# Scheduling scope of the three attention branches: manual order narrowed to the tensor engine in the two narrow branches and removed from the full-width one

A Trainium2 kernel in Tile, reviewed for correctness before it was run.

## The reference

~~~python
import numpy as np
import jax
import jax.numpy as jnp
def _softmax(x, axis=-1):
    return jax.nn.softmax(x, axis=axis)
def _gelu(x):
    return jax.nn.gelu(x, approximate=True)
def _silu(x):
    return jax.nn.silu(x)
def _sigmoid(x):
    return jax.nn.sigmoid(x)
def _layernorm(x, axis=-1, eps=1e-05):
    m = jnp.mean(x, axis=axis, keepdims=True)
    v = jnp.var(x, axis=axis, keepdims=True)
    return (x - m) / jnp.sqrt(v + eps)
def _scatter_add(tgt, idx, src, axis=0):
    return tgt.at[idx].add(src)
def _segment_sum(src, seg, n):
    return jax.ops.segment_sum(src, seg, n)
kernel_name = 'mk_perceiver_d1_seqx_r8_8ccfed'
def setup_inputs(seed: int=0):
    np.random.seed(seed)
    _w = jnp.asarray
    def _rec_inputs():
        import jax
        import jax.numpy as jnp
        _rk = jax.random.key(seed)
        x = 0.002226 + 0.9996 * jax.random.normal(jax.random.fold_in(_rk, 1), (32, 64, 128), jnp.float32)
        _lenS = 64 - jax.random.randint(jax.random.fold_in(_rk, 7), (32,), 0, max(1, 64 // 4) + 1, jnp.int32)
        _lenS2 = 1601 - jax.random.randint(jax.random.fold_in(_rk, 8), (32,), 0, max(1, 1601 // 4) + 1, jnp.int32)
        _ctx_1024P = jax.random.normal(jax.random.fold_in(_rk, 11), (32, 16, 128), jnp.float32)
        _ctx_1024c = jax.random.dirichlet(jax.random.fold_in(_rk, 511), 0.3 * jnp.ones((16,), jnp.float32), (32, 1601))
        _ctx_1024t = jnp.einsum('bsk,bkd->bsd', _ctx_1024c, _ctx_1024P)
        _ctx_1024t = _ctx_1024t * jax.lax.rsqrt(jnp.mean(jnp.square(_ctx_1024t)) + 1e-12) * 0.953939
        ctx_1024 = -0.000125008 + 0.999885 * (_ctx_1024t + 0.3 * jax.random.normal(jax.random.fold_in(_rk, 611), (32, 1601, 128), jnp.float32))
        _validS = jnp.arange(64)[None, :] < _lenS[:, None]
        _validS2 = jnp.arange(1601)[None, :] < _lenS2[:, None]
        _causal = jnp.tril(jnp.ones((64, 64), dtype=bool))
        mask_BxS2_bk0 = jnp.logical_not(jnp.broadcast_to(_validS2[:, :], (32, 1601)))
        return (x, ctx_1024, mask_BxS2_bk0)
    x, ctx_1024, mask_BxS2_bk0 = _rec_inputs()
    def _L0_xattn_setup():
        import jax, jax.numpy as jnp
        import numpy as np
        DIM = 128
        HEADS = 16
        DIM_HEAD = 64
        INNER = HEADS * DIM_HEAD
        EPS = 1e-05
        def layernorm(t, g, b):
            mu = jnp.mean(t, axis=-1, keepdims=True)
            var = jnp.var(t, axis=-1, keepdims=True)
            return (t - mu) * jax.lax.rsqrt(var + EPS) * g + b
        key = jax.random.key(seed)
        ks = jax.random.split(key, 8)
        b, n, m = (8, 512, 64)
        x = jax.random.normal(ks[0], (b, n, DIM), dtype=jnp.float32)
        latents = jax.random.normal(ks[1], (b, m, DIM), dtype=jnp.float32)
        mask = jax.random.randint(ks[2], (b, n), 0, 2).astype(bool)
        s = 0.02
        Wq = jax.random.normal(ks[3], (DIM, INNER), dtype=jnp.float32) * s
        Wkv = jax.random.normal(ks[4], (DIM, 2 * INNER), dtype=jnp.float32) * s
        Wout = jax.random.normal(ks[5], (INNER, DIM), dtype=jnp.float32) * s
        ln_x_g = jnp.ones((DIM,), jnp.float32)
        ln_x_b = jnp.zeros((DIM,), jnp.float32)
        ln_l_g = jnp.ones((DIM,), jnp.float32)
        ln_l_b = jnp.zeros((DIM,), jnp.float32)
        ln_o_g = jnp.ones((DIM,), jnp.float32)
        ln_o_b = jnp.zeros((DIM,), jnp.float32)
        return {'x': x, 'latents': latents, 'mask': mask, 'ln_x_g': ln_x_g, 'ln_x_b': ln_x_b, 'ln_l_g': ln_l_g, 'ln_l_b': ln_l_b, 'Wq': Wq, 'Wkv': Wkv, 'Wout': Wout, 'ln_o_g': ln_o_g, 'ln_o_b': ln_o_b}
    _L0_xattn_all = _L0_xattn_setup()
    _L0_xattn_in = {k: v for k, v in _L0_xattn_all.items() if k in ('ln_x_g', 'ln_x_b', 'ln_l_g', 'ln_l_b', 'Wq', 'Wkv', 'Wout', 'ln_o_g', 'ln_o_b')}
    del _L0_xattn_all
    def _L0_attn_setup():
        import jax, jax.numpy as jnp
        import numpy as np
        import math
        B, S, HID, H = (2, 256, 128, 16)
        D = HID // H
        def _get_slopes(n):
            start = 2 ** (-2 ** (-(math.log2(n) - 3)))
            return np.array([start * 2 ** (-i) for i in range(n)], dtype=np.float32)
        key = jax.random.key(seed)
        ks = jax.random.split(key, 9)
        sc = 1.0 / math.sqrt(HID)
        return {'x': jax.random.normal(ks[0], (B, S, HID), dtype=jnp.float32), 'Wq': jax.random.normal(ks[1], (HID, HID), dtype=jnp.float32) * sc, 'bq': jnp.zeros((HID,), dtype=jnp.float32), 'Wk': jax.random.normal(ks[2], (HID, HID), dtype=jnp.float32) * sc, 'bk': jnp.zeros((HID,), dtype=jnp.float32), 'Wv': jax.random.normal(ks[3], (HID, HID), dtype=jnp.float32) * sc, 'bv': jnp.zeros((HID,), dtype=jnp.float32), 'Wo': jax.random.normal(ks[4], (HID, HID), dtype=jnp.float32) * sc, 'bo': jnp.zeros((HID,), dtype=jnp.float32), 'slopes': jnp.asarray(_get_slopes(H))}
    _L0_attn_all = _L0_attn_setup()
    _L0_attn_in = {k: v for k, v in _L0_attn_all.items() if k in ('Wq', 'bq', 'Wk', 'bk', 'Wv', 'bv', 'Wo', 'bo', 'slopes')}
    del _L0_attn_all
    def _L0_ffn_setup():
        import jax, jax.numpy as jnp
        import numpy as np
        QMAX = 127.0
        def _ste_round(v):
            return v + jax.lax.stop_gradient(jnp.round(v) - v)
        def _act_fake_quant(x, clip_factor):
            scale = jax.nn.sigmoid(clip_factor) * jnp.max(jnp.abs(x)) / QMAX
            return jnp.clip(_ste_round(x / scale), -QMAX - 1.0, QMAX) * scale
        def _weight_fake_quant(w):
            scale = jnp.max(jnp.abs(w), axis=1, keepdims=True) / QMAX
            return jnp.clip(_ste_round(w / scale), -QMAX - 1.0, QMAX) * scale
        key = jax.random.key(seed)
        k1, k2, k3, k4 = jax.random.split(key, 4)
        B, S, H, I = (8, 1024, 128, 352)
        return {'x': jax.random.normal(k1, (B, S, H), dtype=jnp.float32), 'clip_x': jnp.full((1,), 4.0, dtype=jnp.float32), 'clip_down': jnp.full((1,), 4.0, dtype=jnp.float32), 'w_gate': jax.random.normal(k2, (I, H), dtype=jnp.float32) * 0.02, 'w_up': jax.random.normal(k3, (I, H), dtype=jnp.float32) * 0.02, 'w_down': jax.random.normal(k4, (H, I), dtype=jnp.float32) * 0.02}
    _L0_ffn_all = _L0_ffn_setup()
    _L0_ffn_in = {k: v for k, v in _L0_ffn_all.items() if k in ('clip_x', 'clip_down', 'w_gate', 'w_up', 'w_down')}
    del _L0_ffn_all
    return {'x': x, 'ctx_1024': ctx_1024, 'mask_BxS2_bk0': mask_BxS2_bk0, 'L0_xattn_ln_x_g': _L0_xattn_in['ln_x_g'], 'L0_xattn_ln_x_b': _L0_xattn_in['ln_x_b'], 'L0_xattn_ln_l_g': _L0_xattn_in['ln_l_g'], 'L0_xattn_ln_l_b': _L0_xattn_in['ln_l_b'], 'L0_xattn_Wq': _L0_xattn_in['Wq'], 'L0_xattn_Wkv': _L0_xattn_in['Wkv'], 'L0_xattn_Wout': _L0_xattn_in['Wout'], 'L0_xattn_ln_o_g': _L0_xattn_in['ln_o_g'], 'L0_xattn_ln_o_b': _L0_xattn_in['ln_o_b'], 'L0_attn_Wq': _L0_attn_in['Wq'], 'L0_attn_bq': _L0_attn_in['bq'], 'L0_attn_Wk': _L0_attn_in['Wk'], 'L0_attn_bk': _L0_attn_in['bk'], 'L0_attn_Wv': _L0_attn_in['Wv'], 'L0_attn_bv': _L0_attn_in['bv'], 'L0_attn_Wo': _L0_attn_in['Wo'], 'L0_attn_bo': _L0_attn_in['bo'], 'L0_attn_slopes': _L0_attn_in['slopes'], 'L0_ffn_clip_x': _L0_ffn_in['clip_x'], 'L0_ffn_clip_down': _L0_ffn_in['clip_down'], 'L0_ffn_w_gate': _L0_ffn_in['w_gate'], 'L0_ffn_w_up': _L0_ffn_in['w_up'], 'L0_ffn_w_down': _L0_ffn_in['w_down']}
def reference(x, ctx_1024, mask_BxS2_bk0, L0_xattn_ln_x_g, L0_xattn_ln_x_b, L0_xattn_ln_l_g, L0_xattn_ln_l_b, L0_xattn_Wq, L0_xattn_Wkv, L0_xattn_Wout, L0_xattn_ln_o_g, L0_xattn_ln_o_b, L0_attn_Wq, L0_attn_bq, L0_attn_Wk, L0_attn_bk, L0_attn_Wv, L0_attn_bv, L0_attn_Wo, L0_attn_bo, L0_attn_slopes, L0_ffn_clip_x, L0_ffn_clip_down, L0_ffn_w_gate, L0_ffn_w_up, L0_ffn_w_down):
    import jax
    import jax.numpy as jnp
    def _L0_xattn_ref(x, latents, mask, ln_x_g, ln_x_b, ln_l_g, ln_l_b, Wq, Wkv, Wout, ln_o_g, ln_o_b):
        import jax, jax.numpy as jnp
        import numpy as np
        DIM = 128
        HEADS = 16
        DIM_HEAD = 64
        INNER = HEADS * DIM_HEAD
        EPS = 1e-05
        def layernorm(t, g, b):
            mu = jnp.mean(t, axis=-1, keepdims=True)
            var = jnp.var(t, axis=-1, keepdims=True)
            return (t - mu) * jax.lax.rsqrt(var + EPS) * g + b
        b, n, _ = x.shape
        m = latents.shape[1]
        scale = DIM_HEAD ** (-0.5)
        xn = layernorm(x, ln_x_g, ln_x_b)
        ln = layernorm(latents, ln_l_g, ln_l_b)
        q = ln @ Wq
        kv_input = jnp.concatenate((xn, ln), axis=1)
        kv = kv_input @ Wkv
        k, v = jnp.split(kv, 2, axis=-1)
        def heads(t):
            return t.reshape(t.shape[0], t.shape[1], HEADS, DIM_HEAD).transpose(0, 2, 1, 3)
        q, k, v = (heads(q) * scale, heads(k), heads(v))
        sim = jnp.einsum('bhid,bhjd->bhij', q, k)
        mask_full = jnp.concatenate((mask, jnp.ones((b, m), dtype=bool)), axis=1)
        max_neg = -jnp.finfo(sim.dtype).max
        sim = jnp.where(mask_full[:, None, None, :], sim, max_neg)
        attn = jax.nn.softmax(sim.astype(jnp.float32), axis=-1).astype(sim.dtype)
        out = jnp.einsum('bhij,bhjd->bhid', attn, v)
        out = out.transpose(0, 2, 1, 3).reshape(b, m, INNER)
        out = out @ Wout
        return layernorm(out, ln_o_g, ln_o_b)
    def _L0_attn_ref(x, Wq, bq, Wk, bk, Wv, bv, Wo, bo, slopes):
        import jax, jax.numpy as jnp
        import numpy as np
        import math
        B, S, HID, H = (2, 256, 128, 16)
        D = HID // H
        def _get_slopes(n):
            start = 2 ** (-2 ** (-(math.log2(n) - 3)))
            return np.array([start * 2 ** (-i) for i in range(n)], dtype=np.float32)
        b, s, hid = x.shape
        h = slopes.shape[0]
        d = hid // h
        q = (x @ Wq.T + bq).reshape(b, s, h, d).transpose(0, 2, 1, 3)
        k = (x @ Wk.T + bk).reshape(b, s, h, d).transpose(0, 2, 1, 3)
        v = (x @ Wv.T + bv).reshape(b, s, h, d).transpose(0, 2, 1, 3)
        scores = jnp.einsum('bhqd,bhkd->bhqk', q, k) / jnp.sqrt(jnp.float32(d))
        pos = jnp.arange(s)
        dist = (pos[None, :] - pos[:, None]).astype(x.dtype)
        scores = scores + slopes[None, :, None, None] * dist[None, None]
        attn = jax.nn.softmax(scores, axis=-1)
        ctx = jnp.einsum('bhqk,bhkd->bhqd', attn, v)
        ctx = ctx.transpose(0, 2, 1, 3).reshape(b, s, hid)
        return ctx @ Wo.T + bo
    def _L0_ffn_ref(x, clip_x, clip_down, w_gate, w_up, w_down):
        import jax, jax.numpy as jnp
        import numpy as np
        QMAX = 127.0
        def _ste_round(v):
            return v + jax.lax.stop_gradient(jnp.round(v) - v)
        def _act_fake_quant(x, clip_factor):
            scale = jax.nn.sigmoid(clip_factor) * jnp.max(jnp.abs(x)) / QMAX
            return jnp.clip(_ste_round(x / scale), -QMAX - 1.0, QMAX) * scale
        def _weight_fake_quant(w):
            scale = jnp.max(jnp.abs(w), axis=1, keepdims=True) / QMAX
            return jnp.clip(_ste_round(w / scale), -QMAX - 1.0, QMAX) * scale
        xq = _act_fake_quant(x, clip_x[0])
        gate = jnp.einsum('bsh,ih->bsi', xq, _weight_fake_quant(w_gate))
        up = jnp.einsum('bsh,ih->bsi', xq, _weight_fake_quant(w_up))
        h = _act_fake_quant(jax.nn.silu(gate) * up, clip_down[0])
        return jnp.einsum('bsi,hi->bsh', h, _weight_fake_quant(w_down))
    x = x + _L0_xattn_ref(ctx_1024, _layernorm(x, axis=-1), mask_BxS2_bk0, L0_xattn_ln_x_g, L0_xattn_ln_x_b, L0_xattn_ln_l_g, L0_xattn_ln_l_b, L0_xattn_Wq, L0_xattn_Wkv, L0_xattn_Wout, L0_xattn_ln_o_g, L0_xattn_ln_o_b)
    x = x + _L0_attn_ref(_layernorm(x, axis=-1), L0_attn_Wq, L0_attn_bq, L0_attn_Wk, L0_attn_bk, L0_attn_Wv, L0_attn_bv, L0_attn_Wo, L0_attn_bo, L0_attn_slopes)
    x = x + _L0_ffn_ref(_layernorm(x, axis=-1), L0_ffn_clip_x, L0_ffn_clip_down, L0_ffn_w_gate, L0_ffn_w_up, L0_ffn_w_down)
    return x
_drawn_inputs = setup_inputs
def setup_inputs(seed=0):
    import zlib
    import numpy as np
    out = dict(_drawn_inputs(seed))
    spreads = {'L0_xattn_ln_x_g': (1.0, 0.2),
     'L0_xattn_ln_x_b': (0.0, 0.1),
     'L0_xattn_ln_l_g': (1.0, 0.2),
     'L0_xattn_ln_l_b': (0.0, 0.1),
     'L0_xattn_ln_o_g': (1.0, 0.2),
     'L0_xattn_ln_o_b': (0.0, 0.1),
     'L0_attn_bq': (0.0, 0.8),
     'L0_attn_bk': (0.0, 0.8),
     'L0_attn_bv': (0.0, 0.1),
     'L0_attn_bo': (0.0, 0.1)}
    factors = {'L0_xattn_Wq': 2.939, 'L0_ffn_w_gate': 8.0, 'L0_ffn_w_up': 8.0, 'L0_ffn_w_down': 8.0}
    for name, (base, spread) in spreads.items():
        noise = np.random.default_rng([zlib.crc32(name.encode()), seed]).standard_normal(out[name].shape)
        drawn = base * np.exp(spread * noise) if base else spread * noise
        out[name] = jnp.asarray(drawn.astype(out[name].dtype))
    for name, factor in factors.items():
        out[name] = (out[name] * factor).astype(out[name].dtype)
    return out
~~~

## The kernel before

This version deadlocked:

~~~text
DeadlockException: Deadlock detected!
Tile bank_s_17091 (needed by I-17092, InstMatmult from kernel.py::420) is waiting for a slot of tag 's' of pool 'ps_s' (bufs=3); all of that tag's slots are held by bank_s_17082, bank_s_17085, bank_s_17088.
Tile s0_0_2_17080 (needed by I-17084, InstCustomDveAnt from kernel.py::423) is waiting for a slot of tag 's' of pool 'twoc' (bufs=2); all of that tag's slots are held by s0_0_0_17024, s0_0_1_17043.
If the tiles on a line above must be live at the same time, raise bufs= for their tag or give some of them another tag.
  line 812, in kernel: with _tile.TileContext(nc) as tc:
~~~

~~~python
from contextlib import ExitStack
from dataclasses import replace
import concourse.bass as bass
import concourse.tile as tile
from concourse import bass_isa, mybir
from concourse._compat import with_exitstack
FP = mybir.dt.float32
U8 = mybir.dt.uint8
I32 = mybir.dt.int32
AF = mybir.ActivationFunctionType
ALU = mybir.AluOpType
AX = mybir.AxisListType
PSUM = bass.MemoryType.PSUM
P = 128
D = 128
B = 32
SL = 64
NP = B // 2
S2 = 1601
SW = 448
CAPS = [448] * 9 + [320] * 8 + [192] * 7 + [64] * 8
H = 16
E = 64
HD = D // H
FI = 352
EPS = 1e-5
BIG = 1e30
MAGIC = 12582912.0
QMAX = 127.0
@with_exitstack
def perceiver_layer(
    ctx: ExitStack,
    tc: tile.TileContext,
    x, context, mask,
    ln_x_g, ln_x_b, ln_l_g, ln_l_b, wq, wkv, wout, ln_o_g, ln_o_b,
    swq, sbq, swk, sbk, swv, sbv, swo, sbo, slopes,
    clip_x, clip_down, w_gate, w_up, w_down,
    out,
):
    nc = tc.nc
    const = ctx.enter_context(tc.tile_pool(name="const", bufs=1))
    prep = ctx.enter_context(tc.tile_pool(name="prep", bufs=1, side="right"))
    early = ExitStack()
    look = early.enter_context(tc.tile_pool(name="look", bufs=1, side="right"))
    small = ctx.enter_context(tc.tile_pool(name="small", bufs=4))
    ps_s = ctx.enter_context(tc.tile_pool(name="ps_s", bufs=3, space=PSUM))
    ps_t = ctx.enter_context(tc.tile_pool(name="ps_t", bufs=2, space=PSUM))
    ps_m = ctx.enter_context(tc.tile_pool(name="ps_m", bufs=3, space=PSUM))
    def bank_t():
        return ps_t.tile([P, 512], FP, tag="t", name="bank_t")
    def bank_m():
        return ps_m.tile([P, 512], FP, tag="m", name="bank_m")
    def bank_s():
        return ps_s.tile([P, 512], FP, tag="s", name="bank_s")
    def piece(eng, shape, src, name, pool=prep, dtype=FP):
        r = pool.tile(shape, dtype, name=name, tag=name)
        eng.dma_start(out=r, in_=src)
        return r
    heads = wkv.rearrange("d (k c f) -> d k c f", k=2, f=P)
    mk = piece(nc.sync, [B, S2], mask, "mk", look, dtype=U8)
    wq_sb = piece(nc.sync, [P, 8, P], wq.rearrange("d (c f) -> d c f", f=P), "wq_sb", look)
    wk_sb = piece(nc.sync, [P, 8, P], heads[:, 0], "wk_sb", look)
    def row(ap, n=D, name=None):
        return piece(nc.scalar, [P, n], ap.partition_broadcast(P), name, const)
    gl_r, bl_r = row(ln_l_g, name="gl_r"), row(ln_l_b, name="bl_r")
    gx_r, bx_r = row(ln_x_g, name="gx_r"), row(ln_x_b, name="bx_r")
    sw_sb = prep.tile([P, 4, D], FP, name="sw_sb")
    for j, w in enumerate((swq, swk, swv, swo)):
        nc.scalar.dma_start(out=sw_sb[:, j, :], in_=w)
    wv_sb = piece(nc.scalar, [P, 8, P], heads[:, 1], "wv_sb")
    wout_sb = piece(nc.scalar, [P, 8, D], wout.rearrange("(c f) d -> f c d", f=P), "wout_sb")
    sbq_c = piece(nc.scalar, [P, 1], sbq.unsqueeze(1), "sbq_c", const)
    sbk_c = piece(nc.scalar, [P, 1], sbk.unsqueeze(1), "sbk_c", const)
    slo_r = row(slopes, H, name="slo_r")
    sbv_r, sbo_r = row(sbv, name="sbv_r"), row(sbo, name="sbo_r")
    go_r, bo_r = row(ln_o_g, name="go_r"), row(ln_o_b, name="bo_r")
    ones = const.tile([P, P], FP, name="ones")
    nc.vector.memset(ones, 1.0)
    free = const.tile([P, P], FP, name="free")
    nc.vector.tensor_tensor_scan(free, ones, ones, 0.0, ALU.mult, ALU.add)
    square = const.tile([P, 32], FP, name="square")
    nc.vector.transpose(square, free[:, :32])
    own_p = square[:, :1]
    for g in range(1, 4):
        nc.vector.tensor_scalar_add(
            own_p[32 * g : 32 * g + 32], own_p[32 * g : 32 * g + 32], 32.0 * g
        )
    ident = const.tile([P, P], FP, name="ident")
    nc.vector.tensor_scalar(ident, free, own_p, None, ALU.is_equal)
    mhalf = const.tile([P, NP], FP, name="mhalf")
    nc.gpsimd.memset(mhalf, -0.5)
    order = const.tile([1, B], I32, name="order")
    arm = const.tile([1, 1], I32, name="arm")
    most = look.tile([1, B], FP, name="most")
    for cap in sorted(set(CAPS), reverse=True):
        lo = CAPS.index(cap)
        nc.gpsimd.memset(most[:, lo : lo + CAPS.count(cap)], cap * B + B - 0.5)
    back = look.tile([B, S2], FP, name="back")
    units = ones[:B, :1].to_broadcast([B, S2])
    nc.vector.tensor_tensor_scan(back, units, units, float(S2 + 1), ALU.mult, ALU.subtract)
    need = look.tile([B, 1], FP, name="need")
    nc.vector.tensor_tensor_reduce(
        out=back, in0=mk, in1=back, scale=1.0, scalar=0.0,
        op0=ALU.mult, op1=ALU.max, accum_out=need,
    )
    key = look.tile([B, 1], FP, name="key")
    nc.vector.tensor_scalar(key, need, float(B), own_p[:B], ALU.mult, ALU.add)
    bt = bank_t()
    nc.tensor.transpose(bt[:1, :B], key, ident[:B, :B])
    left = look.tile([1, B], FP, name="left")
    nc.vector.tensor_scalar_add(left, bt[:1, :B], -1.0)
    rank = look.tile([1, B], FP, name="rank")
    for r in range(0, B, 8):
        nc.vector.max(out=rank[:, r : r + 8], in_=left)
        if r + 8 < B:
            nc.vector.match_replace(
                out=left, in_to_replace=rank[:, r : r + 8], in_values=left, imm_value=-1.0
            )
    nc.vector.tensor_copy(order, rank)
    nc.vector.tensor_single_scalar(order, order, B - 1, op=ALU.bitwise_and)
    over = look.tile([1, B], FP, name="over")
    nc.vector.tensor_tensor(over, rank, most, ALU.is_gt)
    far = look.tile([1, 1], FP, name="far")
    nc.vector.tensor_reduce(far, over, AX.X, ALU.max)
    nc.vector.tensor_tensor(arm, far, over[:, :1], ALU.add)
    def batch(t, u, engine=mybir.EngineType.SP):
        r = t if u == 0 else B - 1 - t
        return nc.values_load(
            order[:, r : r + 1], engines=[engine], min_val=0, max_val=B - 1,
            skip_runtime_bounds_check_because="five bits of an integer",
        )
    x1 = const.tile([P, NP, D], FP, name="x1")
    def per_tile(st, n):
        return st.unsqueeze(2).to_broadcast([P, n, D])
    def per_col(r, n):
        return r.unsqueeze(1).to_broadcast([P, n, D])
    def normalise(dst, src, n, sq, eng):
        mean = small.tile([P, n], FP, tag=f"mean{n}", name="mean")
        nc.vector.tensor_reduce(mean, src, AX.X, ALU.add)
        nc.vector.tensor_scalar_mul(mean, mean, 1.0 / D)
        eng.tensor_tensor(dst, src, per_tile(mean, n), ALU.subtract)
        nc.scalar.activation(sq, dst, AF.Square)
        rstd = small.tile([P, n], FP, tag=f"rstd{n}", name="rstd")
        nc.vector.tensor_reduce(rstd, sq, AX.X, ALU.add)
        nc.vector.tensor_scalar(rstd, rstd, 1.0 / D, EPS, ALU.mult, ALU.add)
        nc.gpsimd.tensor_tensor(rstd, rstd, mhalf[:, :n], ALU.pow)
        eng.tensor_tensor(dst, dst, per_tile(rstd, n), ALU.mult)
    def affine(dst, n, g, b, eng):
        eng.tensor_tensor(dst, dst, per_col(g, n), ALU.mult)
        eng.tensor_tensor(dst, dst, per_col(b, n), ALU.add)
    turn = [0]
    def evacuate(dst, src):
        turn[0] ^= 1
        if turn[0]:
            nc.scalar.copy(dst, src)
        else:
            nc.vector.tensor_copy(dst, src)
    def transposed(dst, srcs, copy=None):
        n = len(srcs)
        w = srcs[0].shape[0]
        bt = bank_t().rearrange("p (j c) -> p j c", c=P)
        for j, s in enumerate(srcs):
            nc.tensor.transpose(bt[:, j, :w], s, ident[:w, :w])
        (copy or evacuate)(dst, bt[:, :n, :w])
    a_sb = const.tile([P, H, D], FP, name="a_sb")
    b_sb = const.tile([P, H, D], FP, name="b_sb")
    swT = const.tile([P, 4, D], FP, name="swT")
    wqT = look.tile([P, 8, D], FP, name="wqT")
    wkT = look.tile([P, 8, D], FP, name="wkT")
    wvT = prep.tile([P, 8, D], FP, name="wvT")
    def turn_weight(dst, src, c, copy=None):
        transposed(dst[:, c : c + 4, :], [src[:, c + j, :] for j in range(4)], copy)
    def head_products(dst, left, right, scale, g):
        for par in range(2):
            pm = bank_m().rearrange("p (j c) -> p j c", c=D)
            rows = slice(E * par, E * par + E)
            for j in range(4):
                nc.tensor.matmul(
                    pm[:, j, :],
                    lhsT=left[rows, 4 * g + j, :],
                    rhs=right[rows, 4 * g + j, :],
                    start=True,
                    stop=True,
                )
            view = dst.rearrange("p (g j r) c -> p g r j c", g=2, r=2)[:, g, par]
            nc.scalar.mul(view, pm, scale)
    for g in range(2):
        turn_weight(wqT, wq_sb, 4 * g, nc.scalar.copy)
        turn_weight(wkT, wk_sb, 4 * g, nc.vector.tensor_copy)
        head_products(a_sb, wqT, wkT, E ** -0.5, g)
    blk8 = const.tile([P, H // 2], FP, name="blk8")
    sbkx = const.tile([P, H // 2], FP, name="sbkx")
    bias = const.tile([P, H, SL], FP, name="bias")
    def late_constants(k):
        if k == 0:
            for c in (0, 4):
                turn_weight(wvT, wv_sb, c)
        elif k < 3:
            head_products(b_sb, wvT, wout_sb, 1.0, k - 1)
        else:
            turn_weight(swT, sw_sb, 0)
            blk = small.tile([P, H], FP, tag="blk", name="blk")
            nc.vector.tensor_reduce(
                blk, ident.rearrange("p (h d) -> p h d", d=HD), AX.X, ALU.add
            )
            nc.vector.tensor_tensor(blk8, blk[:, : H // 2], blk[:, H // 2 :], ALU.add)
            nc.vector.tensor_scalar(sbkx, blk8, sbk_c, None, ALU.mult)
            dist = small.tile([P, SL], FP, tag="dist", name="dist", bufs=1)
            for r in range(2):
                half = slice(r * SL, (r + 1) * SL)
                nc.vector.tensor_scalar(
                    dist[half], free[half, :SL], own_p[half], float(r * SL),
                    ALU.subtract, ALU.add,
                )
            nc.vector.tensor_tensor(
                bias,
                dist.unsqueeze(1).to_broadcast([P, H, SL]),
                slo_r.unsqueeze(2).to_broadcast([P, H, SL]),
                ALU.mult,
            )
    widths = [min(P, FI - c * P) for c in range((FI + P - 1) // P)]
    NC = len(widths)
    guT = const.tile([P, 2, FI], FP, name="guT")
    dnT = const.tile([P, NC, D], FP, name="dnT")
    x3 = const.tile([P, NP, D], FP, name="x3")
    tops = const.tile([P, NP], FP, name="tops")
    magic = const.tile([P, 1], FP, name="magic")
    nc.gpsimd.memset(magic, -MAGIC)
    clips = []
    for k, clip in enumerate((clip_x, clip_down)):
        c = piece(nc.scalar, [P, 1], clip.partition_broadcast(P), f"clip{k}", const)
        clips.append(c)
    def clip_scales():
        for c in clips:
            nc.scalar.activation(c, c, AF.Exp, scale=-1.0)
            nc.vector.tensor_scalar(c, c, QMAX, QMAX, ALU.mult, ALU.add)
            nc.vector.reciprocal(c, c)
    def ffn_weight(pool, k, c):
        if k < 2:
            w, n = widths[c], D
            src = (w_gate, w_up)[k][c * P : c * P + w, :]
        else:
            w, n = P, FI
            src = w_down
        nat = pool.tile([P, FI], FP, tag="nat", name=f"nat{k}{c}", bufs=1)
        nc.sync.dma_start(out=nat[:w, :n], in_=src)
        nat = nat[:w, :n]
        s = small.tile([P, 1], FP, tag="ws", name="ws")
        nc.vector.tensor_reduce(s[:w], nat, AX.X, ALU.max, apply_absolute_value=True)
        nc.vector.tensor_scalar_mul(s[:w], s[:w], 1.0 / QMAX)
        rs = small.tile([P, 1], FP, tag="wrs", name="wrs")
        nc.vector.reciprocal(rs[:w], s[:w])
        nc.gpsimd.tensor_scalar(nat, nat, rs[:w], QMAX, ALU.mult, ALU.min)
        nc.gpsimd.tensor_scalar(nat, nat, -QMAX - 1.0, MAGIC, ALU.max, ALU.add)
        nc.gpsimd.tensor_scalar(nat, nat, MAGIC, s[:w], ALU.subtract, ALU.mult)
        if k < 2:
            transposed(guT[:, k, c * P : c * P + w].unsqueeze(1), [nat])
        else:
            for j, wj in enumerate(widths):
                bt = bank_t()
                nc.tensor.transpose(bt[:wj, :D], nat[:, j * P : j * P + wj], ident)
                evacuate(dnT[:wj, j, :], bt[:wj, :D])
    def attention(actx, name, caps):
        keep = actx.enter_context(tc.tile_pool(name=f"keep{name}", bufs=1))
        two = actx.enter_context(tc.tile_pool(name=f"two{name}", bufs=2))
        narrow = max(caps) <= SW
        def cap(t, u):
            return caps[t if u == 0 else B - 1 - t]
        def shape(t, u):
            nt, rest = divmod(cap(t, u) - SL, P)
            return nt, rest, [P] * (1 + nt) + [rest] * (rest > 0), SL + cap(t, u)
        n_max = [max(len(shape(t, u)[2]) for t in range(NP)) for u in range(2)]
        k_max = [max(shape(t, u)[3] for t in range(NP)) for u in range(2)]
        NX, NA = (3, 2) if narrow else (1, 1)
        xns = [
            [keep.tile([P, n_max[u], D], FP, name=f"xn{u}_{i}", tag=f"xn{u}_{i}") for i in range(NX)]
            for u in range(2)
        ]
        addends = [
            [keep.tile([P, k_max[u]], FP, name=f"ad{u}_{i}", tag=f"ad{u}_{i}") for i in range(NA)]
            for u in range(2)
        ]
        vxs = [
            keep.tile([P, H // 2, 2, 2, HD + 1], FP, name=f"vx{i}", tag=f"vx{i}") for i in range(2)
        ]
        lat = [slice(u * SL, (u + 1) * SL) for u in range(2)]
        tok = [lat[1], lat[0]]
        for u in range(2):
            for x_ in xns[u]:
                nc.gpsimd.memset(x_[lat[u], 0, :], 0.0)
                if not narrow:
                    nc.gpsimd.memset(x_[:, n_max[u] - 1, :], 0.0)
            for a_ in addends[u]:
                nc.gpsimd.memset(a_[:, lat[u]], 0.0)
        def clear_values():
            for i in range(2):
                nc.gpsimd.memset(vxs[i], 0.0)
                for r in range(2):
                    nc.gpsimd.memset(vxs[i][r * SL : (r + 1) * SL, :, :, r, HD:], 1.0)
        masks, lns, lnTs, xTs, qTs, oTs, probs, pTs = {}, {}, {}, {}, {}, {}, {}, {}
        def load_x(t, u):
            nc.sync.dma_start(
                out=x1[lat[u], t, :],
                in_=x[bass.ds(batch(t, u), 1)].rearrange("b i d -> (b i) d"),
            )
        def load(t, u):
            r = xns[u][t % NX]
            nt, rest, _, _ = shape(t, u)
            first = S2 - cap(t, u)
            b = batch(t, u)
            rows = context[bass.ds(b, 1)].rearrange("b s d -> (b s) d")
            nc.sync.dma_start(out=r[tok[u], 0, :], in_=rows[first : first + SL])
            lo = first + SL
            if nt:
                nc.sync.dma_start(
                    out=r[:, 1 : 1 + nt, :],
                    in_=rows[lo : lo + nt * P].rearrange("(p n) d -> p n d", n=nt),
                )
            if rest:
                nc.sync.dma_start(out=r[:rest, 1 + nt, :], in_=rows[S2 - rest :])
            m = two.tile([P, cap(t, u)], U8, tag=f"mask{u}", name=f"mask{t}_{u}")
            nc.sync.dma_start(
                out=m,
                in_=mask[bass.ds(b, 1)].rearrange("b s -> (b s)")[first:].partition_broadcast(P),
            )
            masks[t, u] = m
        def rstd_of(mv, n, twice=False):
            rstd = small.tile([P, n], FP, tag=f"rstd{n}{name}", name="rstd")
            nc.vector.tensor_scalar(
                rstd, mv[:, :, 1], 1.0 + EPS if twice else 1.0, EPS * EPS if twice else EPS,
                ALU.mult, ALU.add,
            )
            nc.gpsimd.tensor_tensor(rstd, rstd, mhalf[:, :n], ALU.pow)
            return rstd
        def latents(t):
            n = two.tile([P, D], FP, tag="ln", name=f"ln{t}")
            norm1(n, x1[:, t, :], twice=True)
            nc.vector.tensor_tensor(n, n, gl_r, ALU.mult)
            nc.vector.tensor_tensor(n, n, bl_r, ALU.add)
            lns[t] = n
        def latents_T(t):
            lnT = two.tile([P, P], FP, tag="lnT", name=f"lnT{t}")
            transposed(lnT.unsqueeze(1), [lns[t]], nc.scalar.copy)
            lnTs[t] = lnT
        def prepare(t, u):
            nt, rest, tiles, sk = shape(t, u)
            n_all = len(tiles)
            xn = xns[u][t % NX][:, :n_all]
            st = small.tile([P, n_max[u], 6], FP, tag=f"st{name}{u}", name="st")
            mv = small.tile([P, n_max[u], 2], FP, tag=f"mv{name}{u}", name="mv")
            for n in range(n_all):
                nc.vector.bn_stats(out=st[:, n, :], in_=xn[:, n, :])
                nc.vector.bn_aggr(out=mv[:, n, :], in_=st[:, n, :])
            rstd = rstd_of(mv[:, :n_all], n_all)
            shift = small.tile([P, n_max[u]], FP, tag=f"shift{name}{u}", name="shift")
            nc.vector.scalar_tensor_tensor(
                shift[:, :n_all], mv[:, :n_all, 0], -1.0, rstd, ALU.mult, ALU.mult
            )
            for n in range(n_all):
                nc.scalar.activation(
                    xn[:, n, :], xn[:, n, :], AF.Identity,
                    bias=shift[:, n : n + 1], scale=rstd[:, n : n + 1],
                )
            affine(xn, n_all, gx_r, bx_r, nc.vector)
            nc.gpsimd.tensor_copy(xn[lat[u], 0, :], lns[t][lat[u]])
            m, ad = masks.pop((t, u)), addends[u][t % NA]
            lo, hi = SL, SL + nt * P
            nc.gpsimd.tensor_scalar(
                ad[:, tok[u]], m[:, :SL], BIG, -BIG, ALU.mult, ALU.add
            )
            if nt:
                nc.gpsimd.tensor_scalar(
                    ad[:, P : P + nt * P].rearrange("q (n p) -> q n p", p=P),
                    m[:, lo:hi].rearrange("q (p n) -> q n p", n=nt),
                    BIG, -BIG, ALU.mult, ALU.add,
                )
            if rest:
                nc.gpsimd.tensor_scalar(
                    ad[:, P + nt * P : sk], m[:, hi:], BIG, -BIG, ALU.mult, ALU.add
                )
        def keys_T(t, u):
            nt, rest, _, sk = shape(t, u)
            xn = xns[u][t % NX]
            xT = two.tile(
                [P, k_max[u]], FP, tag=f"xT{u}", name=f"xT{t}_{u}", bufs=2 if narrow else 1
            )
            view = xT[:, : (1 + nt) * P].rearrange("p (n c) -> p n c", c=P)
            for n in range(0, 1 + nt, 4):
                e = min(n + 4, 1 + nt)
                transposed(view[:, n:e, :], [xn[:, j, :] for j in range(n, e)], nc.scalar.copy)
            if rest:
                transposed(xT[:, (1 + nt) * P :].unsqueeze(1), [xn[:rest, 1 + nt, :]])
            xTs[t, u] = xT
        def queries(t, h4):
            if h4 == 0:
                qTs[t] = two.tile([P, 2, H, SL], FP, tag="qT", name=f"qT{t}")
            pm = bank_m()
            for j in range(4):
                nc.tensor.matmul(
                    pm[:, j * P : (j + 1) * P], lhsT=a_sb[:, h4 + j, :], rhs=lnTs[t],
                    start=True, stop=True,
                )
            nc.scalar.copy(
                qTs[t][:, :, h4 : h4 + 4, :].rearrange("p u h i -> p h u i"),
                pm.rearrange("p (h u i) -> p h u i", h=4, u=2),
            )
        def logits(t, c, us):
            den = small.tile([P, len(us)], FP, tag=f"den{name}", name="den")
            for i, u in enumerate(us):
                sk = shape(t, u)[3]
                w = qTs[t][:, u, 2 * c : 2 * c + 2, :].rearrange("p h i -> p (h i)")
                s = two.tile(
                    [P, k_max[u]], FP, tag=f"s{u}" if narrow else "s", name=f"s{t}_{u}_{c}",
                    bufs=4 if narrow else 2,
                )[:, :sk]
                pieces = [(k, min(k + 512, sk)) for k in range(0, sk, 512)]
                low = small.tile([P, len(pieces)], FP, tag=f"low{name}{u}", name="low")
                for j, (k, e) in enumerate(pieces):
                    ps = bank_s()
                    nc.tensor.matmul(
                        ps[:, : e - k], lhsT=w, rhs=xTs[t, u][:, k:e], start=True, stop=True
                    )
                    nc.vector.tensor_tensor_reduce(
                        out=s[:, k:e], in0=ps[:, : e - k], in1=addends[u][t % NA][:, k:e],
                        scale=-1.0, scalar=3e38 if j == 0 else low[:, j - 1 : j],
                        op0=ALU.add, op1=ALU.min, accum_out=low[:, j : j + 1],
                    )
                nc.scalar.activation(
                    s, s, AF.Exp, bias=low[:, len(pieces) - 1 :], scale=-1.0,
                    accum_out=den[:, i : i + 1],
                )
                probs[t, u, c] = s
            rden = small.tile([P, len(us)], FP, tag=f"rden{name}", name="rden")
            nc.vector.reciprocal(rden, den)
            for i, u in enumerate(us):
                s = probs[t, u, c]
                nc.vector.tensor_scalar_mul(s, s, rden[:, i : i + 1])
        def turned(t, c, u):
            nt, rest, tiles, _ = shape(t, u)
            n_all = len(tiles)
            odd = c % 2
            if not odd:
                pTs[t, u, c] = two.tile(
                    [P, n_max[u], 2, P], FP, tag=f"pT{u}" if narrow else "pT",
                    name=f"pT{t}_{u}_{c}", bufs=2 if narrow else 1,
                )
            pT = pTs[t, u, c - odd]
            if 2 * n_all <= 4:
                if odd:
                    bt = bank_t()[:, : 2 * n_all * P].rearrange("p (n o c) -> p n o c", o=2, c=P)
                    for o in range(2):
                        s = probs.pop((t, u, c - 1 + o))
                        for n in range(n_all):
                            nc.tensor.transpose(
                                bt[:, n, o, :], s[:, n * P : (n + 1) * P], ident
                            )
                    nc.scalar.copy(pT[:, :n_all], bt)
                return
            s = probs.pop((t, u, c))
            for n in range(0, 1 + nt, 4):
                e = min(n + 4, 1 + nt)
                bt = bank_t().rearrange("p (j c) -> p j c", c=P)
                for j in range(n, e):
                    nc.tensor.transpose(bt[:, j - n, :], s[:, j * P : (j + 1) * P], ident)
                nc.scalar.copy(pT[:, n:e, odd, :], bt[:, : e - n, :])
            if rest:
                bt = bank_t()
                nc.tensor.transpose(bt[:rest, :P], s[:, (1 + nt) * P :], ident)
                evacuate(pT[:rest, 1 + nt, odd, :], bt[:rest, :P])
        def attend(t, c, u):
            if t not in oTs:
                oTs[t] = two.tile(
                    [P, H, 2, SL], FP, tag="oT", name=f"oT{t}", bufs=2 if narrow else 1
                )
            pT = pTs.pop((t, u, c))
            po = bank_m()
            xn = xns[u][t % NX]
            tiles = shape(t, u)[2]
            for n, k in enumerate(tiles):
                nc.tensor.matmul(
                    po[:, : 2 * P], lhsT=xn[:k, n, :],
                    rhs=pT[:k, n].rearrange("p o c -> p (o c)"),
                    start=(n == 0), stop=(n == len(tiles) - 1),
                )
            nc.vector.tensor_copy(
                oTs[t][:, 2 * c : 2 * c + 4, u, :],
                po[:, : 2 * P].rearrange("p (h i) -> p h i", i=SL),
            )
        def norm1(dst, src, twice=False):
            st = small.tile([P, 1, 6], FP, tag="st1", name="st1")
            nc.vector.bn_stats(out=st[:, 0, :], in_=src)
            mv = small.tile([P, 1, 2], FP, tag="mv1", name="mv1")
            nc.vector.bn_aggr(out=mv[:, 0, :], in_=st[:, 0, :])
            rstd = rstd_of(mv, 1, twice)
            nc.vector.tensor_scalar(dst, src, mv[:, 0, 0:1], rstd, ALU.subtract, ALU.mult)
        own = {}
        def project(t, part, parts=2):
            if part == 0:
                own[t] = bank_m()
            pm, oT = own[t], oTs[t]
            for h in range(H // parts * part, H // parts * (part + 1)):
                nc.tensor.matmul(
                    pm[:, :D], lhsT=oT[:, h].rearrange("p u i -> p (u i)"), rhs=b_sb[:, h, :],
                    start=(h == 0), stop=(h == H - 1),
                )
            if part < parts - 1:
                return
            oTs.pop(t)
            o = two.tile([P, D], FP, tag="o", name=f"o{t}")
            norm1(o, pm[:, :D])
            nc.vector.tensor_tensor(o, o, go_r, ALU.mult)
            nc.vector.tensor_tensor(o, o, bo_r, ALU.add)
            nc.vector.tensor_tensor(x1[:, t, :], x1[:, t, :], o, ALU.add)
            xl = two.tile([P, D], FP, tag="xl", name=f"xl{t}")
            norm1(xl, x1[:, t, :])
            own[t] = xl
        def self_T(t):
            xlT = two.tile([P, 2, 2, SL], FP, tag="xlT", name=f"xlT{t}")
            bt = bank_t()
            nc.tensor.transpose(bt[:, :P], own[t], ident)
            nc.scalar.copy(
                xlT,
                bt[:, :P].rearrange("p (u i) -> p u i", u=2).unsqueeze(2)
                .to_broadcast([P, 2, 2, SL]),
            )
            own[t] = xlT
        def self_qkv(t):
            xlT = own[t]
            pm = bank_m()
            nc.tensor.matmul(pm[:, :P], lhsT=swT[:, 0, :], rhs=xlT[:, :, 0, :], start=True, stop=True)
            nc.tensor.matmul(pm[:, P : 2 * P], lhsT=swT[:, 1, :], rhs=xlT[:, :, 0, :], start=True, stop=True)
            pv = pm[:, 2 * P :]
            for u in range(2):
                nc.tensor.matmul(
                    pv[:, u * D : (u + 1) * D],
                    lhsT=xlT[:, u].rearrange("p r i -> p (r i)"),
                    rhs=swT[:, 2, :], start=True, stop=True,
                )
            q = two.tile([P, P], FP, tag="q", name=f"q{t}")
            nc.vector.tensor_scalar(q, pm[:, :P], sbq_c, HD ** -0.5, ALU.add, ALU.mult)
            kx = two.tile([P, 2, H // 2, SL], FP, tag="kx", name=f"kx{t}")
            for h in range(H // 2):
                nc.scalar.activation(
                    kx[:, :, h, :], pm[:, P : 2 * P].rearrange("p (u k) -> p u k", u=2),
                    AF.Identity, bias=sbkx[:, h : h + 1], scale=blk8[:, h : h + 1],
                )
            for r in range(2):
                half = slice(r * SL, (r + 1) * SL)
                nc.vector.tensor_tensor(
                    vxs[t % 2][half, :, :, r, :HD],
                    pv[half].rearrange("p (u j r d) -> p r j u d", u=2, r=2, d=HD)[:, r],
                    sbv_r[half].rearrange("p (j r d) -> p r j d", r=2, d=HD)[:, r]
                    .unsqueeze(2).to_broadcast([SL, H // 2, 2, HD]),
                    ALU.add,
                )
            own[t] = q, kx
        def self_softmax(t):
            q, kx = own[t]
            ps = [bank_s(), bank_s()]
            for g in range(2):
                half = slice(g * SL, (g + 1) * SL)
                for u in range(2):
                    nc.tensor.matmul(
                        ps[g][u * SL : (u + 1) * SL, :],
                        lhsT=q[half, u * SL : (u + 1) * SL],
                        rhs=kx[half, u].rearrange("p h k -> p (h k)"),
                        start=True, stop=True,
                    )
            p = two.tile([P, H, SL], FP, tag="p", name=f"p{t}", bufs=1)
            stat = small.tile([P, H], FP, tag="stat", name="stat")
            for g in range(2):
                hs = slice(g * 8, g * 8 + 8)
                nc.vector.tensor_tensor(
                    p[:, hs], ps[g].rearrange("p (h k) -> p h k", k=SL), bias[:, hs], ALU.add
                )
                nc.vector.tensor_reduce(stat[:, hs], p[:, hs], AX.X, ALU.max)
                nc.vector.tensor_tensor(
                    p[:, hs], p[:, hs],
                    stat[:, hs].unsqueeze(2).to_broadcast([P, 8, SL]), ALU.subtract,
                )
                nc.scalar.activation(p[:, hs], p[:, hs], AF.Exp)
            own[t] = p
        def self_pT(t):
            pf = own[t].rearrange("p h k -> p (h k)")
            pT = two.tile([P, H // 2, P], FP, tag="spT", name=f"spT{t}", bufs=1)
            for j in range(0, H // 2, 4):
                transposed(
                    pT[:, j : j + 4, :],
                    [pf[:, (j + i) * P : (j + i + 1) * P] for i in range(4)],
                    nc.scalar.copy,
                )
            own[t] = pT
        def self_values(t):
            pT = own[t]
            W = 4 * (HD + 1)
            pc = bank_m()
            for j in range(H // 2):
                nc.tensor.matmul(
                    pc[:, j * W : (j + 1) * W],
                    lhsT=pT[:, j, :], rhs=vxs[t % 2][:, j].rearrange("p u r d -> p (u r d)"),
                    start=True, stop=True,
                )
            cx = two.tile([P, D], FP, tag="cx", name=f"cx{t}")
            rs = small.tile([P, H // 2, 2], FP, tag="rs", name="rs")
            for u in range(2):
                half = slice(u * SL, (u + 1) * SL)
                mine = pc[half, : H // 2 * W].rearrange(
                    "p (j u r d) -> p u j r d", u=2, r=2, d=HD + 1
                )[:, u]
                nc.vector.reciprocal(rs[half], mine[:, :, :, HD])
                nc.vector.tensor_tensor(
                    cx[half].rearrange("p (j r d) -> p j r d", r=2, d=HD),
                    mine[:, :, :, :HD],
                    rs[half].unsqueeze(3).to_broadcast([SL, H // 2, 2, HD]),
                    ALU.mult,
                )
            own[t] = cx
        def self_cT(t):
            cT = two.tile([P, P], FP, tag="cT", name=f"cT{t}")
            transposed(cT.unsqueeze(1), [own[t]], nc.scalar.copy)
            own[t] = cT
        def self_out(t):
            po = bank_m()
            nc.tensor.matmul(po[:, :D], lhsT=own.pop(t), rhs=swT[:, 3, :], start=True, stop=True)
            o = two.tile([P, D], FP, tag="so", name=f"so{t}")
            nc.vector.tensor_tensor(o, po[:, :D], sbo_r, ALU.add)
            nc.vector.tensor_tensor(x1[:, t, :], x1[:, t, :], o, ALU.add)
            norm1(x3[:, t, :], x1[:, t, :])
            nc.vector.tensor_reduce(
                tops[:, t : t + 1], x3[:, t, :], AX.X, ALU.max, apply_absolute_value=True
            )
        if narrow:
            steps = [(t, c, (0, 1)) for t in range(NP) for c in range(H // 2)]
        else:
            steps = [(t, c, (u,)) for t in range(NP) for u in range(2) for c in range(H // 2)]
        CH = len(steps) // NP
        later = {}
        def at(step, f, *args):
            later.setdefault(step, []).append((f, args))
        for i, (t, c, us) in enumerate(steps):
            for u in us:
                at(i + 2, turned, t, c, u)
                if c % 2:
                    at(i + 3 + (u if narrow else 0), attend, t, c - 1, u)
        for t in range(NP):
            s0, e = CH * t, CH * (t + 1)
            chain = (4, 5, 7, 8, 10, 13, 14, 15, 16) if narrow else (4, 5, 9, 10, 12, 16, 17, 18, 19)
            if narrow and t == NP - 1:
                for i in range(4):
                    at(s0 + 5 + 2 * i, project, t, i, 4)
            else:
                at(e + chain[0], project, t, 0)
                at(e + chain[1], project, t, 1)
            for k, f in zip(
                chain[2:],
                (self_T, self_qkv, self_softmax, self_pT, self_values, self_cT, self_out),
            ):
                at(e + k, f, t)
            if t + 1 < NP:
                wait = 0 if narrow else 6
                at(s0 + wait, latents, t + 1)
                at(s0 + wait + 2, latents_T, t + 1)
                for i in range(4):
                    at(e - 6 + i if not narrow else e - 5 + i, queries, t + 1, 4 * i)
            if narrow:
                for u in range(2):
                    if t + 1 < NP:
                        at(s0 + 1 + 2 * u, prepare, t + 1, u)
                        at(s0 + 5 + u, keys_T, t + 1, u)
                    if t + 2 < NP:
                        at(s0 + 5, load_x, t + 2, u)
                        at(s0 + 5, load, t + 2, u)
            else:
                for u in range(2):
                    if t + 1 < NP:
                        at(s0 + 2, load_x, t + 1, u)
                    if (t, u) != (NP - 1, 1):
                        nxt = (t + u, 1 - u)
                        at(s0 + 8 * u + 3, load, *nxt)
                        at(s0 + 8 * u + 5, prepare, *nxt)
                        at(s0 + 8 * u + 6, keys_T, *nxt)
        for k in range(4):
            at(1 + k, late_constants, k)
        at(1, clear_values)
        at(CH + 1, clip_scales)
        for i, kc in enumerate([(k, c) for k in range(2) for c in range(NC)] + [(2, 0)]):
            at(CH + 2 + 2 * i, ffn_weight, two, *kc)
        start = [(0, 0), (0, 1)] if narrow else [(0, 0)]
        for u in range(2):
            load_x(0, u)
        for t, u in start:
            load(t, u)
        if narrow:
            for u in range(2):
                load_x(1, u)
                load(1, u)
        latents(0)
        latents_T(0)
        for i in range(4):
            queries(0, 4 * i)
        for t, u in start:
            prepare(t, u)
            keys_T(t, u)
        for i in range(max(later) + 1):
            if i < len(steps):
                logits(*steps[i])
            for f, args in later.get(i, ()):
                f(*args)
    early.close()
    which = nc.values_load(
        arm, min_val=0, max_val=2, skip_runtime_bounds_check_because="a sum of two booleans"
    )
    for k in tc.Switch(which, 3):
        with ExitStack() as actx, tc.manual_schedule():
            attention(actx, "abc"[k], (CAPS, [SW] * B, [S2] * B)[k])
    with ExitStack() as fctx:
        ff = fctx.enter_context(tc.tile_pool(name="ff", bufs=1))
        fw = fctx.enter_context(tc.tile_pool(name="fw", bufs=2))
        def act_scale(top, cl, name):
            mx = ff.tile([P, 1], FP, name=f"mx_{name}", tag=f"mx_{name}")
            nc.vector.tensor_reduce(mx, top, AX.X, ALU.max)
            s = ff.tile([P, 1], FP, name=f"s_{name}", tag=f"s_{name}")
            nc.gpsimd.partition_all_reduce(s, mx, P, bass_isa.ReduceOp.max)
            nc.vector.tensor_tensor(s, s, cl, ALU.mult)
            rs = ff.tile([P, 1], FP, name=f"rs_{name}", tag=f"rs_{name}")
            nc.vector.reciprocal(rs, s)
            return s, rs
        def rounded(dst, src, rs):
            nc.vector.tensor_scalar(dst, src, rs, QMAX, ALU.mult, ALU.min)
            nc.vector.tensor_scalar(dst, dst, -QMAX - 1.0, MAGIC, ALU.max, ALU.add)
        s_x, rs_x = act_scale(tops, clips[0], "x")
        TB = 512
        NB = NP * P // TB
        hT = [
            ff.tile([P, NC, TB], FP, name=f"hT{i}", tag=f"hT{i}") for i in range(NB)
        ]
        mxs = ff.tile([P, NB * NC], FP, name="mxs")
        nc.gpsimd.memset(mxs, 0.0)
        for i in range(NB):
            xi = x3[:, 4 * i : 4 * i + 4, :]
            rounded(xi, xi, rs_x)
            xqT = fw.tile([P, 4, P], FP, tag="xqT", name="xqT")
            transposed(
                xqT, [xi[:, j, :] for j in range(4)],
                lambda dst, src: nc.scalar.activation(dst, src, AF.Identity, bias=magic),
            )
            rhs = xqT.rearrange("p t c -> p (t c)")
            for c, w in enumerate(widths):
                ps = [bank_s(), bank_s()]
                for k in range(2):
                    nc.tensor.matmul(
                        ps[k][:w, :], lhsT=guT[:, k, c * P : c * P + w], rhs=rhs,
                        start=True, stop=True,
                    )
                h = hT[i][:w, c, :]
                sg = fw.tile([P, TB], FP, tag="sg", name="sg")
                nc.scalar.activation(sg[:w], ps[0][:w, :], AF.Silu, scale=s_x[:w])
                nc.vector.scalar_tensor_tensor(
                    h, ps[1][:w, :], s_x[:w], sg[:w], ALU.mult, ALU.mult
                )
                nc.vector.tensor_reduce(
                    mxs[:w, i * NC + c : i * NC + c + 1], h, AX.X, ALU.max,
                    apply_absolute_value=True,
                )
        s_h, rs_h = act_scale(mxs, clips[1], "h")
        for i in range(NB):
            for c, w in enumerate(widths):
                h = hT[i][:w, c, :]
                rounded(h, h, rs_h[:w])
                nc.scalar.activation(h, h, AF.Identity, bias=magic[:w])
            for j in range(4):
                t = 4 * i + j
                pm = bank_m()
                for c, w in enumerate(widths):
                    nc.tensor.matmul(
                        pm[:, :D], lhsT=hT[i][:w, c, j * P : (j + 1) * P], rhs=dnT[:w, c, :],
                        start=(c == 0), stop=(c == NC - 1),
                    )
                y = fw.tile([P, D], FP, tag="y", name="y", bufs=8)
                nc.vector.scalar_tensor_tensor(
                    y, pm[:, :D], s_h, x1[:, t, :], ALU.mult, ALU.add
                )
                for u, q in enumerate((nc.sync, nc.scalar)):
                    engine = (mybir.EngineType.SP, mybir.EngineType.Activation)[u]
                    dst = out[bass.ds(batch(t, u, engine), 1)].rearrange("b i d -> (b i) d")
                    dst = replace(dst, dep_tracking_offset=(2 * t + u) * SL * D)
                    q.dma_start(out=dst, in_=y[u * SL : (u + 1) * SL, :])
_INS = [
    "x", "ctx_1024", "mask_BxS2_bk0",
    "L0_xattn_ln_x_g", "L0_xattn_ln_x_b", "L0_xattn_ln_l_g", "L0_xattn_ln_l_b",
    "L0_xattn_Wq", "L0_xattn_Wkv", "L0_xattn_Wout", "L0_xattn_ln_o_g", "L0_xattn_ln_o_b",
    "L0_attn_Wq", "L0_attn_bq", "L0_attn_Wk", "L0_attn_bk", "L0_attn_Wv", "L0_attn_bv",
    "L0_attn_Wo", "L0_attn_bo", "L0_attn_slopes",
    "L0_ffn_clip_x", "L0_ffn_clip_down", "L0_ffn_w_gate", "L0_ffn_w_up", "L0_ffn_w_down",
]
_OUTS = [((B, SL, D), "float32")]
def kernel(**inputs):
    import numpy as _np
    import concourse.bacc as _bacc
    import concourse.tile as _tile
    from concourse import mybir as _mybir
    from concourse.bass_utils import run_bass_kernel_spmd as _run
    nc = _bacc.Bacc("TRN2", target_bir_lowering=False, num_devices=1)
    arrays, args = {}, []
    for name in _INS:
        a = _np.ascontiguousarray(inputs[name])
        arrays[f"in_{name}_dram"] = a
        args.append(nc.dram_tensor(f"in_{name}_dram", a.shape, _mybir.dt.from_np(a.dtype), kind="ExternalInput").ap())
    for i, (shape, dtype) in enumerate(_OUTS):
        dt = _mybir.dt.from_np(_np.dtype(dtype))
        args.append(nc.dram_tensor(f"out_{i}_dram", shape, dt, kind="ExternalOutput").ap())
    with _tile.TileContext(nc) as tc:
        perceiver_layer(tc, *args)
    r = _run(nc, [arrays], core_ids=[0])
    got = tuple(r.results[0][f"out_{i}_dram"] for i in range(len(_OUTS)))
    return got[0]
~~~

## The change

The attention body is emitted three times under `tc.Switch`, for tight caps, uniform 448-wide caps and the full 1601-wide context. The change keeps the written order only for TensorE in the two narrow bodies, so the hand-placed software pipeline of `later` steps governs the matmul stream while the other engines are scheduled by Tile. The full-width body has smaller buffers and goes back to fully automatic scheduling, which can run the transposes that free its `s` tiles ahead of the blocked logits.

~~~diff
--- before.py
+++ after.py
@@ -710,9 +710,11 @@
     which = nc.values_load(
         arm, min_val=0, max_val=2, skip_runtime_bounds_check_because="a sum of two booleans"
     )
     for k in tc.Switch(which, 3):
-        with ExitStack() as actx, tc.manual_schedule():
+        with ExitStack() as actx:
+            if k < 2:
+                actx.enter_context(tc.manual_schedule(engines={mybir.EngineType.PE}))
             attention(actx, "abc"[k], (CAPS, [SW] * B, [S2] * B)[k])
     with ExitStack() as fctx:
         ff = fctx.enter_context(tc.tile_pool(name="ff", bufs=1))
         fw = fctx.enter_context(tc.tile_pool(name="fw", bufs=2))
~~~

## The check

The check is the build for the chip, then a run in the instruction-level simulator with its race detector on. The run must end, and the outputs must be finite and agree with the reference within bounds. The ways it can end:

A. it passes
B. a data race: two accesses to the same memory (SBUF, PSUM or DRAM) that nothing orders, a PSUM bank conflict among them
C. a semaphore race: a wait that different increments can meet, or an increment or clear that is not ordered with a wait and can change what the wait sees
D. deadlock or hang: instructions wait on each other for ever, whether the build finds the cycle, the simulator stops, or the run times out
E. NaN or inf turns up in an output or on the way
F. wrong values: finite, but they differ from the reference by more than the check allows
G. a read of memory that was never written or still holds another tile's data, or an access out of bounds
H. the build refuses the kernel: no space, an operand or instruction that the hardware rules do not allow, or a check of the builder such as low-precision accumulation
I. the chip stops the program with an error

## The review, before the run

Only scheduling changes. Operands, shapes and pools are untouched, so the main risk is slots.

**Why the old form stuck.** In branch c, `s` has `bufs=... else 2`. `logits` of step 2 writes a third `s` tile before `turned` of step 0, which is queued by `at(i + 2, turned, ...)` and runs after it. With 1665 columns there are four pieces and three `ps_s` banks. In-order PE therefore stops at the fourth matmul, ahead of the transposes that would free `s`.

**Branch c, now automatic.**
- `s`: the blocked write needs the transposes of step i-2. They need `bank_t`, which `logits` does not use, and `pT`, which has one buffer. In `later[i]`, `attend` is inserted one iteration before the next even `turned`, so `pT` is released first. `attend` needs one `bank_m`, and at most one other is held, by `project`. The chain is free to move.
- `oT` has one buffer. `attend(t+1, 0)` at step e+4 writes the next `oT` before `project(t, 0)` at e+4 and `project(t, 1)` at e+5. Its copy waits while holding one `bank_m`. `project` takes a second of three, and both parts are PE work that is already ready. `oT` is then released.
- `xT{u}`, `xn` and `addends` have one buffer each. `keys_T` for `(t+1, 0)` runs at s0+14, after the last `logits` for u=0 at s0+7. `load` for it comes at s0+11, after the last `attend` at s0+10.

**Branches a and b, PE in written order.** If the written order alone never exceeds a tag's slots, the earliest unscheduled instruction can always proceed, because each tag is filled in order. Counts:
- `s{u}`: an even tile may live until the odd `turned`, three steps later, so four are live against `bufs=4`.
- `pT{u}`: `attend` for u=1 comes at c+5 and the next even tile at c+4, so two are live against 2. The third starts at c+6.
- `oT`, `qT` and `xT`: two live against 2; `lnT`: one.
- `bank_m`: the project bank plus one transient, against 3. The last tile's four-part `project` holds one as well.
- `bank_s`: two in `self_softmax`, against 3. `bank_t`: one at a time.
- `p` and `spT` are live for three steps and one step, in a period of eight, against 1.
- `mask{u}`: the t+2 load is at s0+5, after the t+1 `prepare` at s0+1 or s0+3.

**Data dependencies.** Accesses go through pool tiles, so reordered DVE, ACT, Pool and DMA work still gets Tile's semaphores. `xn` rotates over three: the load at s0+5 reuses the buffer whose last `attend` was at s0+3, and the dependency is tracked.

**PSUM.** `project` keeps one bank for its chain, with `start=(h == 0)`. The other packed groups are single start/stop matmuls on separate columns or quadrants, so no open sum loses its written bits (Trainium skill, PSUM page).

**Uninitialised reads.** Narrow caps have `rest == 0`. The wide branch clears the last `xn` tile before one row of it is loaded. `vxs` and `mxs` are set before use.

**Numerics.** The double layernorm factor v(1+eps)+eps² is exact. Masked logits get -1e30 with latents always present, so no row is empty. Branch choice is safe: masks have at most 400 ones, so branch a or b runs and c is only built.

**Context order.** `manual_schedule` is now entered before the branch's pools and leaves after them, which is clean nesting.

**Least trusted place:** the `engines=` form of `manual_schedule`, whose exact rule is not visible here, together with branch c's reliance on the scheduler to look past two blocked tags.

A 0.83, B 0.02, C 0.01, D 0.06, E 0.01, F 0.02, G 0.01, H 0.03, I 0.01

Forecast: A

## The result

The version passed the check.

## Why

**What the earlier deadlock shows.** In code order, branch c first writes `s0_0_0` in step 0 and `s0_0_1` in step 1. Then `logits` of step 2 writes `s0_0_2`, and only after it does `turned` of step 0 run, through `at(i + 2, turned, t, c, u)`. With `bufs=4 if narrow else 2`, `s0_0_2` waits for slots held by `s0_0_0` and `s0_0_1`.

Those two tiles are freed by the transposes in `turned`, which are TensorE work. The row is 64 + 1601 = 1665 columns, cut by `range(0, sk, 512)` into four pieces, and `ps_s` has three banks. Three matmuls fill `bank_s_17082`, `bank_s_17085` and `bank_s_17088`. The fourth needs `bank_s_17091` and waits for the reductions, which wait for `s0_0_2`. Under the written order the freeing transposes stand behind that fourth matmul, so the circle closes.

**Why it is open now.** Branch c has no manual schedule: `if k < 2:` excludes it. The transposes take `bank_t` and `pT`, not `ps_s`, so Tile can place them ahead of the blocked matmul. They release `s0_0_0`, the reductions proceed and the banks drain.

`pT` has one buffer here. `later` receives `attend` for a pair one loop iteration before the next even `turned`, and both fall in the same step, so `pT` is read before it is written again.

**The second tight place in branch c** is `oT`, also one buffer. The code writes the next `oT` in `attend` at step e+4, ahead of both `project` calls for the old one at e+4 and e+5. The copy that fills it waits while its `bank_m` is held. `project` takes a second of three banks, needs no `s` tile, and its 16 matmuls are ready, so Tile can run them and free the old `oT`.

**Branches a and b.** TensorE keeps the written order, so the written order is counted against the slots.
- `s{u}`: where a cap of 64 or 192 gives at most two tiles (`s1` in branch a), an even tile lives until the odd `turned`, three steps later, and four are live against four. Elsewhere `turned` comes two steps later and three are live.
- `pT{u}`: for u=1, `attend` comes at c+5 and the next even tile at c+4. Two are live, against two; the third comes at c+6.
- A row is at most 64 + 448 = 512 columns, one piece, so one `bank_s` per `logits` row.
- `bank_m`: one held by `project`, one transient, against three.

Data order does not rest on the manual schedule. Accesses go through pool tiles, so Tile adds the waits when the other engines are reordered.

**A slip that would break it (not run).** `if k < 3:` would put TensorE back in written order in branch c, and by the count above the same circle returns even with the other engines free. By contrast, `bufs=3` for `s{u}` would, at the small caps of branch a, leave the fourth `s1` tile waiting for a transpose that comes after its own `logits`. That row holds one of three `ps_s` banks and `turned` follows in the same step, so by this count TensorE would still reach the transpose; this was not run either.

**What is not settled.** The masks hold at most 400 true columns, and the first cap is 448, so `over[:, :1]` is 0 and `arm` is 0 or 1. Branch c is therefore built but not executed on these inputs: the pass shows that it can be scheduled, not that its values are right. One run executes one of branches a and b, and which one is not shown. No run separates the two halves of the change, and the earlier message names only `twoc` and the shared `ps_s`. It does not show whether branches a and b would have built under the full manual schedule, nor what the `engines=` argument guarantees beyond this build.

## On a chip

The simulator pass leaves branch c without an executed run, by the code's own mask bound, and says nothing about time. The shipped Exp table was measured up to 165 ULP off (Trainium skill, "ScalarE: Activation LUTs"); nothing shown tells whether the simulator models that, so the margin of the value check on a chip is open.

## The review in hindsight

The forecast was right. The deciding step was "In-order PE therefore stops at the fourth matmul, ahead of the transposes that would free `s`." It came from counting four pieces against three banks and two `s` tiles, which tied the earlier message to one cause and showed that removing the written order in branch c opens it.

The review then looked for the next place of the same kind. It found `oT`, where the code writes the new tile before the old one is finished, and counted the `bank_m` slots needed to get past it. For branches a and b it counted the main tags in written order, which is a cautious test when TensorE may not look ahead.

It also said that branch c is only built on these inputs, so the pass means less there. It named `engines=` as its least trusted place; the pass shows that the argument is accepted here and gives a schedule that ends, and no more. No real flaw stands out.

## What to carry to other kernels

When an engine is held to written order, count for each tag how many tiles are live at each point of that order. If an instruction waits for a slot that later work on the same engine must free, the build can deadlock, as the first version did. When one body is emitted for several sizes, count each size separately: four pieces against three banks, behind a blocked `s` tile, stop TensorE where one piece fits. Check also which branch the test inputs select, since a branch that is only built has its values untested.
